# A change to a kernel

A Trainium2 kernel in raw Bass. Each change is traced through the code before it is run; then its result is given, and at the end why.

## The inputs

From the reference program:

~~~python
kernel_name = 'mk_gps_d1_gnn_r32_6d92fe'
~~~

The reference program's inputs, by name, type and shape:

~~~text
x: float32 [625, 1024]
src: int32 [10000]
dst: int32 [10000]
L0_gnn_W: float32 [4, 1024, 256]
L0_gnn_a_l: float32 [4, 256]
L0_gnn_a_r: float32 [4, 256]
L0_mix_w_qkv: float32 [1024, 3072]
L0_mix_w_o: float32 [1024, 1024]
L0_ffn_weight: float32 [1024, 1024]
L0_ffn_bias: float32 [1024]
~~~

## The kernel

This version passes the check below. Parts that the changes do not touch are left out, as marked.

~~~python
import concourse.bass as bass
from concourse import mybir
from contextlib import ExitStack
def gps_layer(nc, x, edges, a_lr, weights, ffn_weights, bias, out):
    f32, f32r, bf16 = mybir.dt.float32, mybir.dt.float32r, mybir.dt.bfloat16
    f16, i16, i32, fp8 = mybir.dt.float16, mybir.dt.int16, mybir.dt.int32, mybir.dt.float8e4
    ALU, ACT = mybir.AluOpType, mybir.ActivationFunctionType
    AX = mybir.AxisListType
    ds = bass.ds
    N, D = x.shape
    P = 125
    NT = N // P
    KT = D // 128
    HEADS, F = 4, 256
    CH = 512
    DK, PAIR = 64, 128
    NPAIR = D // PAIR
    HP = NPAIR // 2
    E = edges.shape[1]
    ET = E // P
    SEG = ET // NT
    QUAD = 4
    HALF = (N + 1) // 2 + 1
    NPAD = 2 * ((N + 1) // 2)
    BASE = 4096
    GROUP_SEGS = [(0, 1), (2, 3), (4,)]
    NG = len(GROUP_SEGS)
    assert max(len(g) for g in GROUP_SEGS) * SEG * P < BASE and NT * P == N and ET * P == E
    MAGIC = 12582912.0
    NEG = -1.0e38
    NEG_FLOOR = -4.0e37
    SLOPE, LN_EPS, DEN_EPS = 0.2, 1e-5, 1e-6
    Z_CH, KV_CH, Q_CH = 2, 4, 2
    RQ = (Z_CH + KV_CH) * KT
    UPS = 2 * NT
    NU = D // CH * KT
    ctx = ExitStack()
    with ctx:
        base = (nc.sbuf_base + 31) // 32 * 32
        AREA = 60480
        RAW, WHI, WLO = 126016, 134208, 142400
        KVO, CNT, MSK, ELB, GAT = 150592, 154752, 161024, 167296, 172320
        PHI, TERN, TMP, FRAW, IOTA, END = 174752, 184992, 193184, 203424, 207520, 208800
        ctx.enter_context(nc.sbuf_tensor("arena", [128, END], mybir.dt.uint8))
        def at(name, shape, dtype, offset):
            return nc.alloc_sbuf_tensor_at(name, shape, dtype, offset=base + offset)
        def sb(name, shape, dtype=f32):
            return ctx.enter_context(nc.sbuf_tensor(name, shape, dtype))
        x_sb = at("x_sb", [P, NT, D], f32, 0)
        act_hi = at("act_hi", [128, KT, N], f32r, 20480)
        act_lo = at("act_lo", [128, KT, N], f32r, 40480)
        z_hi = at("z_hi", [P, NT, D], f32r, AREA)
        z_lo = at("z_lo", [P, NT, D], f32r, AREA + 20480)
        k_sb = at("k_sb", [P, NT, CH], f32, AREA + 40960)
        v_sb = at("v_sb", [P, NT, HP, PAIR + 1], f32, AREA + 51200)
        onehot_dst = at("onehot_dst", [P, SEG, NPAD], bf16, AREA)
        onehot_src = at("onehot_src", [P, SEG, HALF], bf16, AREA + 20032)
        csum = at("csum", [P, NT, HALF], f32, AREA + 32768)
        row_t_sb = at("row_t_sb", [128, 2, 4, P], f32, AREA + 40960)
        alr = at("alr", [P, 2, D], f32, AREA + 48512)
        edge_i = at("edge_i", [P, 2, ET], i32, AREA + 56704)
        half_i = at("half_i", [P, 2, ET], i32, AREA + 57344)
        dst_f = at("dst_f", [P, ET], f32, AREA + 57984)
        src_half = at("src_half", [P, ET], f32, AREA + 58304)
        src_worth = at("src_worth", [P, ET], f32, AREA + 58624)
        wo_hi = at("wo_hi", [128, KT, D], f32r, AREA)
        wo_lo = at("wo_lo", [128, KT, D], f32r, AREA + 32768)
        w_raw = at("w_raw", [128, QUAD, CH], f32, RAW)
        w_hi = at("w_hi", [128, QUAD, CH], f32r, WHI)
# ... lines 70 to 87 left out
        f_raw = at("f_raw", [128, 2, CH], f32, FRAW)
        above = at("above", [128, 2, CH], fp8, IOTA)
        bias_sb = at("bias_sb", [P, D], f32, PHI)
        quant_t = at("quant_t", [128, 2, KT, 128], bf16, PHI + 4096)
        tmp = at("tmp", [P, NT, CH], f32, TMP)
        unpack = at("unpack", [P, NT, HALF], f32, TMP)
        rows = at("rows", [P, 2, D], f32, TMP)
        iota = at("iota", [P, NPAD], f16, IOTA)
        ident = sb("ident", [128, 128])
        ones = sb("ones", [128, 128])
        zeros = sb("zeros", [P, P], f16)
        bn = sb("bn", [P, 2, 6])
        mv = sb("mv", [P, NT, 2])
        ln = sb("ln", [P, NT, 9])
        elr = sb("elr", [P, NT, 2 * HEADS])
        sm = sb("sm", [P, UPS, 6])
        ssum = sb("ssum", [P, UPS])
        rsum = sb("rsum", [P, UPS])
        den = sb("den", [P, 2, 2 * NPAIR])
        amax = sb("amax", [P, NT + 1])
        gmax = sb("gmax", [1, 1])
        abs_sum = sb("abs_sum", [128, NU + 1])
        scales = sb("scales", [128, 8])
        ps = ctx.enter_context(nc.psum_tensor("ps", [128, 8, 512], f32))
        pt_ps = ps[:, 5:7, :].rearrange("p b (c q) -> p (b c) q", q=128)
        AGG = 7
        def sem(name):
            return ctx.enter_context(nc.semaphore(name))
        edges_in, alr_in, bias_in = sem("edges_in"), sem("alr_in"), sem("bias_in")
        row_t_in = sem("row_t_in")
        x_in = [sem(f"x_in{t}") for t in range(NT)]
        raw_in = [sem(f"raw_in{s}") for s in range(QUAD)]
# ... lines 120 to 123 left out
        oh_ready, oh_used = sem("oh_ready"), sem("oh_used")
        count_done = sem("count_done")
        bank_free = sem("bank_free")
        ln_a, ln_std = sem("ln_a"), sem("ln_std")
# ... lines 128 to 149 left out
        wo_done, x1, centred_in = sem("wo_done"), sem("x1"), sem("centred_in")
# ... lines 151 to 154 left out
        LNS = 10
        ELS = 4
        EL0 = 1 + Z_CH * NT * ELS
        QT_STEP = 2 * KT - NT
        TERN_FIRST = 6
        NUNIT = HEADS * NT
        UNIT_STEPS = [5, 6, 7, 9, 10, 11, 12, 13, 14, 15]
        EL_STEP = 3
        def unit(u):
            return u // NT, u % NT
        def stream_q(i):
            return RQ + i if i < QUAD else RQ + QUAD + 2 * (i - QUAD) + 1
        def stream_o(i):
            return RQ + QUAD + 2 * i if i < NU - QUAD else RQ + NU + i
        NSTREAM = RQ + 2 * NU
        EARLY = RQ + QUAD
        block = ctx.enter_context(nc.Block())
        @block.sync
        def _(sp):
            sp.dma_start(edge_i[:], edges.rearrange("a (p t) -> p a t", p=P)).then_inc(edges_in, 16)
            for t in range(NT):
                sp.dma_start(x_sb[:, t, :], x[t * P:(t + 1) * P, :]).then_inc(x_in[t], 16)
                if t < QUAD:
                    sp.dma_start(w_raw[:, t, :], weights[t]).then_inc(raw_in[t], 16)
            sp.dma_start(alr[:], bass.AP(a_lr.tensor, 0, [[0, P], [1, 2 * D]])).then_inc(alr_in, 16)
            def load_quad(q):
                for s in range(QUAD):
                    sp.wait_ge(w_ready, q * QUAD + (s + 1 - QUAD))
                    sp.dma_start(w_raw[:, s, :], weights[ds(q * QUAD + s, 1)].rearrange("a p n -> p (a n)"))\
                      .then_inc(raw_in[s], 16)
            for s in range(2):
                sp.dma_start(f_raw[:, s, :], ffn_weights[s]).then_inc(f_in[s], 16)
            with sp.Fori(1, NU // 2) as h:
                for s in range(2):
                    sp.wait_ge(f_abs, h * 2 + (s - 1))
                    sp.dma_start(f_raw[:, s, :], ffn_weights[ds(h * 2 + s, 1)].rearrange("a p n -> p (a n)"))\
                      .then_inc(f_in[s], 16)
            for s in range(2):
                sp.wait_ge(f_abs, NU + s - 1)
                sp.dma_start(f_raw[:, s, :], ffn_weights[s]).then_inc(f_in[s], 16)
            QA = EARLY // QUAD + 1
            with sp.Fori(1, QA) as q:
                load_quad(q)
            with sp.Fori(QA, NSTREAM // QUAD) as q:
                load_quad(q)
                for s in range(2):
                    u = (q - QA) * 2 + (s + 2)
                    sp.wait_ge(f_tern, u - 1)
                    sp.dma_start(f_raw[:, s, :], ffn_weights[ds(u, 1)].rearrange("a p n -> p (a n)"))\
                      .then_inc(f_in[s], 16)
            for u in range(2 + 2 * (NSTREAM // QUAD - QA), NU):
                sp.wait_ge(f_tern, u - 1)
                sp.dma_start(f_raw[:, u % 2, :], ffn_weights[u]).then_inc(f_in[u % 2], 16)
            sp.wait_ge(qt_done, 2 * NT)
            sp.dma_start(bias_sb[:], bass.AP(bias.tensor, 0, [[0, P], [1, D]])).then_inc(bias_in, 16)
            for t in range(NT):
                for c in range(2):
                    sp.wait_ge(y_ready, 2 * t + c + 1)
                    sp.dma_start(out[t * P:(t + 1) * P, c * CH:(c + 1) * CH],
                                 x_sb[:, t, c * CH:(c + 1) * CH]).then_inc(stored, 16)
            sp.wait_ge(stored, 16 * 2 * NT)
        @block.gpsimd
        def _(pool):
            pool.iota(iota[:], [[1, NPAD]], base=0, channel_multiplier=0,
                      allow_small_or_imprecise_dtypes=True).then_inc(consts, 1)
            pool.memset(zeros[:], 0.0).then_inc(consts, 1)
            pool.memset(ones[:], 1.0).then_inc(consts, 1)
            pool.memset(ident[:], 0.0).then_inc(consts, 1)
            pool.wait_ge(consts, 4)
            pool.affine_select(out=ident[:], in_=ident[:], compare_op=ALU.not_equal, fill=1.0, base=0,
                               pattern=[[-1, 128]], channel_multiplier=1).then_inc(consts, 1)
            pool.memset(kv_blocks[:], 0.0).then_inc(kv_zero, 1)
            def lo_quad(q):
                for s in range(QUAD):
                    pool.wait_ge(w_hi_ready, q * QUAD + (s + 1))
                    pool.tensor_tensor(w_lo[:, s, :], w_raw[:, s, :], w_hi[:, s, :].bitcast(f32),
                                       ALU.subtract).then_inc(w_ready, 1)
            lo_quad(0)
            for t in range(NT):
                for b in range(2):
                    pool.wait_ge(row_t_in, 2 * t + b + 1)
                    sl = (slice(None), slice(4 * b, 4 * b + 4), slice(t * P, (t + 1) * P))
                    pool.tensor_tensor(act_lo[sl], row_t_sb[:, b, :, :], act_hi[sl].bitcast(f32),
                                       ALU.subtract).then_inc(act_ready, 1)
            with pool.Fori(1, EARLY // QUAD) as q:
                lo_quad(q)
            def lo_q(i):
                pool.wait_ge(w_hi_ready, stream_q(i) + 1)
                pool.tensor_tensor(w_lo[:, i % QUAD, :], w_raw[:, stream_q(i) % QUAD, :],
                                   w_hi[:, i % QUAD, :].bitcast(f32), ALU.subtract).then_inc(w_ready, 1)
            def lo_o(i):
                c, k = i // KT, i % KT
                pool.wait_ge(w_hi_ready, stream_o(i) + 1)
                pool.tensor_tensor(wo_lo[:, k, c * CH:(c + 1) * CH], w_raw[:, stream_o(i) % QUAD, :],
                                   wo_hi[:, k, c * CH:(c + 1) * CH].bitcast(f32),
                                   ALU.subtract).then_inc(w_ready, 1)
            for i in range(NU):
                lo_o(i)
                if i + QUAD < NU:
                    lo_q(i + QUAD)
            pool.wait_ge(bias_in, 16)
            for t in range(NT):
                pool.wait_ge(centred_in, t + 1)
                pool.tensor_tensor(x_sb[:, t, :], x_sb[:, t, :], bias_sb[:], ALU.add).then_inc(biased, 1)
        @block.scalar
        def _(act):
            def hi_unit(slot):
                act.activation(w_hi[:, slot, :], w_raw[:, slot, :], ACT.Copy).then_inc(w_hi_ready, 1)
            def row(t):
                act.wait_ge(ln_a, LNS * t + 5)
                act.activation(ln[:, t, 1:2], ln[:, t, 0:1], ACT.Sqrt).then_inc(ln_std, 1)
                if t >= 2:
                    act.wait_ge(row_t, 2 * (t - 1))
                act.activation(rows[:, t % 2, :], x_sb[:, t, :], ACT.Identity, bias=ln[:, t, 7:8]).then_inc(row_mid, 1)
                act.wait_ge(row_mid, t + 1)
                act.wait_ge(ln_a, LNS * (t + 1))
                act.activation(rows[:, t % 2, :], rows[:, t % 2, :], ACT.Identity, scale=ln[:, t, 6:7])\
                   .then_inc(row_ready, 1)
            def split_rows(t):
                for b in range(2):
                    src = pt_ps[:, 4 * b:4 * b + 4, :P]
                    act.wait_ge(row_t, 2 * t + b + 1)
                    act.activation(act_hi[:, 4 * b:4 * b + 4, t * P:(t + 1) * P], src, ACT.Copy)
                    if t >= 1:
                        act.wait_ge(act_ready, 2 * (t - 1) + b + 1)
                    act.activation(row_t_sb[:, b, :, :], src, ACT.Copy).then_inc(row_t_in, 1)
            def copy_counts(g):
                for nt in range(NT):
                    act.wait_ge(count_done, g * NT + nt + 1)
                    act.activation(packed[:, g, nt, :], ps[:P, nt, :HALF], ACT.Copy).then_inc(bank_free, 1)
            def abs_of(us):
                for u in us:
                    act.wait_ge(f_in[u % 2], 16 * (u // 2 + 1))
                    act.activation(f_raw[:, u % 2, :], f_raw[:, u % 2, :], ACT.Abs,
                                   accum_out=abs_sum[:, u:u + 1]).then_inc(f_abs, 1)
            for s in range(QUAD):
                act.wait_ge(raw_in[s], 16)
                hi_unit(s)
            row(0)
            split_rows(0)
            row(1)
            abs_of(range(0, 4))
            copy_counts(0)
            split_rows(1)
            row(2)
            abs_of(range(4, 10))
            split_rows(2)
            row(3)
            row(4)
            abs_of(range(10, NU))
            copy_counts(1)
            split_rows(3)
            split_rows(4)
            copy_counts(2)
            def step_split(ci, k, q):
                s = k % QUAD
                act.wait_ge(raw_in[s], q * 16 + 16)
                if k < KT - 1:
                    act.wait_ge(w_used, ci * (KT - 1) + (k + 1))
                else:
                    act.wait_ge(proj_done, ci * NT + NT)
                hi_unit(s)
            with act.Fori(0, Z_CH) as c:
                for k in range(KT - 1):
                    step_split(c, k, c * 2 + (k // QUAD + 1))
# ... lines 320 to 324 left out
                for nt in range(NT):
                    act.wait_ge(bank_free, (c + NG) * NT + (nt + 1))
                    act.activation(z_hi[:, nt, ds(c * CH, CH)], tmp[:, nt, :], ACT.Copy).then_inc(z_hi_ready, 1)
            def phi(dst, ci, round_, between=None):
                def exp(nt):
                    act.wait_ge(kq_min, round_ * NT + (nt + 1))
                    act.activation(dst[:, nt, :], dst[:, nt, :], ACT.Exp).then_inc(kq_exp, 1)
# ... lines 332 to 340 left out
            def exps_of(u, un):
                b = u % 2
                act.wait_ge(st, un * 6 + 6)
                act.wait_ge(pr, un * 2 + 1)
                act.activation(exp_a[:], score[:, b, :], ACT.Exp, bias=sm[:, u, 2:3]).then_inc(exps, 1)
                act.activation(exp_b[:], score[:, b, :], ACT.Exp, bias=sm[:, u, 3:4], scale=SLOPE).then_inc(exps, 1)
# ... lines 347 to 361 left out
                    def split():
                        ci = j * 2 + (Z_CH + g // KT)
                        step_split(ci, g % KT, ci * 2 + (g % KT // QUAD + 1))
# ... lines 365 to 377 left out
            def hi_at(dst, pos):
                act.wait_ge(raw_in[pos % QUAD], 16 * (pos // QUAD + 1))
                act.activation(dst, w_raw[:, pos % QUAD, :], ACT.Copy).then_inc(w_hi_ready, 1)
            def hi_q(i):
                ci, k = Z_CH + KV_CH + i // KT, i % KT
                if i + QUAD < NU:
                    if k < KT - 1:
                        act.wait_ge(w_used, ci * (KT - 1) + k + 1)
                    else:
                        act.wait_ge(proj_done, ci * NT + NT)
                    hi_at(w_hi[:, i % QUAD, :], stream_q(i + QUAD))
            def copy_q_t(i):
                c, t = i // NT, i % NT
                act.wait_ge(qt_done, i + 1)
                act.activation(q_t[:, HP * c:HP * c + HP, t * P:(t + 1) * P],
                               pt_ps[:, 4 * (i % 2):4 * (i % 2) + 4, :P], ACT.Copy).then_inc(qt_free, 1)
# ... lines 394 to 406 left out
            def second_ln(t):
                act.wait_ge(x1, X1S * t + 7)
                act.activation(centred[:, t, :], x_sb[:, t, :], ACT.Identity, bias=ln[:, t, 7:8]).then_inc(centred_in, 1)
                act.activation(ln[:, t, 1:2], ln[:, t, 0:1], ACT.Sqrt).then_inc(ln_std, 1)
            for t in range(NT):
                for b in range(2):
# ... lines 413 to 417 left out
                    second_ln(t - 1)
            second_ln(NT - 1)
            for t in range(NT):
                for b in range(2):
                    act.wait_ge(quant_ps, 2 * t + b + 1)
                    if t >= 2:
                        act.wait_ge(ffn_done, 2 * (t - 1))
                    act.activation(quant_t[:, t % 2, 4 * b:4 * b + 4, :P],
                                   ps[:, 6 + b, :].rearrange("p (c q) -> p c q", q=128)[:, :, :P],
                                   ACT.Copy, bias=-MAGIC).then_inc(quant_ready, 1)
        @block.vector
        def _(dve):
            def rstd(t, signal, n):
                c = ln[:, t, :]
                dve.reciprocal(c[:, 2:3], c[:, 1:2]).then_inc(signal, 1)
                dve.wait_ge(signal, n + 1)
                dve.tensor_tensor(c[:, 3:4], c[:, 2:3], c[:, 2:3], ALU.mult).then_inc(signal, 1)
                dve.wait_ge(signal, n + 2)
                dve.tensor_tensor(c[:, 4:5], c[:, 3:4], c[:, 0:1], ALU.mult).then_inc(signal, 1)
                dve.wait_ge(signal, n + 3)
                dve.tensor_scalar(c[:, 5:6], c[:, 4:5], -0.5, 1.5, ALU.mult, ALU.add).then_inc(signal, 1)
                dve.wait_ge(signal, n + 4)
                dve.tensor_tensor(c[:, 6:7], c[:, 5:6], c[:, 2:3], ALU.mult).then_inc(signal, 1)
                dve.wait_ge(signal, n + 5)
            dve.wait_ge(edges_in, 16)
            dve.tensor_copy(dst_f[:], edge_i[:, 1, :]).then_inc(idx, 1)
            dve.tensor_scalar(half_i[:, 0, :], edge_i[:, 0, :], 1, None, ALU.arith_shift_right).then_inc(idx, 1)
            dve.tensor_scalar(half_i[:, 1, :], edge_i[:, 0, :], 1, None, ALU.bitwise_and).then_inc(idx, 1)
            dve.wait_ge(idx, 3)
            dve.tensor_copy(src_half[:], half_i[:, 0, :]).then_inc(idx, 1)
            dve.tensor_scalar(src_worth[:], half_i[:, 1, :], float(BASE - 1), 1.0, ALU.mult, ALU.add).then_inc(idx, 1)
            dve.wait_ge(idx, 5)
            dve.wait_ge(consts, 5)
            def onehots(n):
                with dve.Fori(n * SEG // QUAD, (n + 1) * SEG // QUAD) as q:
                    slot = (q - n * SEG // QUAD) * QUAD
                    for s in range(QUAD):
                        dve.wait_ge(oh_used, q * QUAD + (s + 1))
                        dve.tensor_scalar(onehot_dst[:, ds(slot + s, 1), :].rearrange("p a n -> p (a n)"), iota[:], dst_f[:, ds(q * QUAD + s, 1)], None,
                                          ALU.is_equal).then_inc(oh_ready, 1)
                        dve.tensor_scalar(onehot_src[:, ds(slot + s, 1), :].rearrange("p a n -> p (a n)"), iota[:, :HALF], src_half[:, ds(q * QUAD + s, 1)],
                                          src_worth[:, ds(q * QUAD + s, 1)], ALU.is_equal, ALU.mult)\
                           .then_inc(oh_ready, 1)
            def statistics(n):
                dve.wait_ge(x_in[n], 16)
                for h in range(2):
                    dve.bn_stats(bn[:, h, :], x_sb[:, n, h * CH:(h + 1) * CH]).then_inc(ln_a, 1)
                dve.wait_ge(ln_a, LNS * n + 2)
                dve.bn_aggr(mv[:, n, :], bn[:].rearrange("p a b -> p (a b)")).then_inc(ln_a, 1)
                dve.wait_ge(ln_a, LNS * n + 3)
                dve.tensor_scalar(ln[:, n, 0:1], mv[:, n, 1:2], LN_EPS, None, ALU.add).then_inc(ln_a, 1)
                dve.tensor_scalar(ln[:, n, 7:8], mv[:, n, 0:1], -1.0, None, ALU.mult).then_inc(ln_a, 1)
                dve.wait_ge(ln_std, n + 1)
                rstd(n, ln_a, LNS * n + 5)
            for n in range(NT - 1):
                onehots(n)
                statistics(n)
            statistics(NT - 1)
            onehots(NT - 1)
            dve.wait_ge(f_abs, NU)
            dve.reduce_sum(abs_sum[:, NU:NU + 1], abs_sum[:, :NU], axis=AX.X).then_inc(fscale, 1)
            dve.wait_ge(row_t, 2 * NT)
            ups = 0
            dve.wait_ge(bank_free, NG * NT)
            for g in range(NG):
                pk, un, cs = packed[:, g, :, :], unpack[:], csum[:]
                dve.tensor_scalar(un, pk, -BASE / 2.0 + 48.0, 1.0 / BASE, ALU.add, ALU.mult).then_inc(up, 1)
                ups += 1
                dve.wait_ge(up, ups)
                dve.tensor_scalar(un, un, MAGIC, MAGIC, ALU.add, ALU.subtract).then_inc(up, 1)
                ups += 1
                dve.wait_ge(up, ups)
                dve.scalar_tensor_tensor(pk, un, -float(BASE), pk, ALU.mult, ALU.add).then_inc(up, 1)
                if g == 0:
                    dve.tensor_copy(cs, un).then_inc(up, 1)
                elif g < NG - 1:
                    dve.tensor_tensor(cs, cs, un, ALU.add).then_inc(up, 1)
                else:
                    dve.tensor_tensor(counts[:, :, 1:NPAD:2], cs[:, :, :NPAD // 2], un[:, :, :NPAD // 2],
                                      ALU.add).then_inc(up, 1)
                ups += 2
                dve.wait_ge(up, ups)
            for g in range(1, NG - 1):
                dve.tensor_tensor(packed[:, 0, :, :], packed[:, 0, :, :], packed[:, g, :, :], ALU.add).then_inc(up, 1)
                ups += 1
                dve.wait_ge(up, ups)
            dve.tensor_tensor(counts[:, :, 0:NPAD:2], packed[:, 0, :, :NPAD // 2],
                              packed[:, NG - 1, :, :NPAD // 2], ALU.add).then_inc(up, 1)
            ups += 1
            dve.wait_ge(up, ups)
            dve.tensor_scalar(no_edge[:], counts[:], 0.0, NEG, ALU.is_equal, ALU.mult).then_inc(up, 1)
            ups += 1
            dve.wait_ge(up, ups)
# ... lines 511 to 513 left out
            with dve.Fori(0, Z_CH) as c:
                for nt in range(NT):
                    for a in range(2):
                        for side in range(2):
# ... lines 518 to 520 left out
                            dve.scalar_tensor_tensor(
                                out=junk[:], in0=tmp[:, nt, a * F:(a + 1) * F], scalar=1.0,
                                in1=alr[:, side, ds(c * CH + a * F, F)], op0=ALU.mult, op1=ALU.mult,
                                accum_out=elr[:, nt, ds(c * 2 + (side * HEADS + a), 1)]).then_inc(el, 1)
                    dve.wait_ge(el, (c * NT + nt) * ELS + (ELS + 1))
                    dve.wait_ge(z_hi_ready, c * NT + (nt + 1))
                    dve.tensor_tensor(z_lo[:, nt, ds(c * CH, CH)], tmp[:, nt, :],
                                      z_hi[:, nt, ds(c * CH, CH)].bitcast(f32), ALU.subtract).then_inc(z_used, 1)
            dve.wait_ge(z_used, (1 + Z_CH) * NT)
            dve.wait_ge(fs_ps, 1)
            dve.tensor_scalar(scales[:, 0:1], ps[:, 7, 0:1], 1.0 / (D * D), None, ALU.mult).then_inc(fscale, 1)
            dve.wait_ge(fscale, 2)
            dve.tensor_scalar(scales[:, 1:2], scales[:, 0:1], 0.5, None, ALU.mult).then_inc(fscale, 1)
            dve.tensor_scalar(scales[:, 2:3], scales[:, 0:1], -0.5, None, ALU.mult).then_inc(fscale, 1)
            dve.wait_ge(fscale, 4)
            dve.sem_inc(kq_ready, NT)
            dve.memset(v_sb[:, :, :, PAIR:PAIR + 1], 1.0).then_inc(ones_v, 1)
            dve.sem_inc(pr, 1)
            def phi(dst, round_, ci):
                def end(nt):
                    dve.wait_ge(kq_exp, round_ * NT + (nt + 1))
                    dve.scalar_tensor_tensor(dst[:, nt, :], tmp[:, nt, :], 1.0, dst[:, nt, :],
                                             ALU.add, ALU.max).then_inc(kq_ready, 1)
                for nt in range(NT):
                    dve.wait_ge(bank_free, (ci + NG) * NT + (nt + 1))
                    dve.tensor_scalar(dst[:, nt, :], tmp[:, nt, :], 0.0, None, ALU.min).then_inc(kq_min, 1)
                    if nt >= 1:
                        end(nt - 1)
                end(NT - 1)
# ... lines 550 to 568 left out
            def probs(u, j):
                a, dt = unit(u)
                un = j * UPS + u
                dve.wait_ge(exps, un * 2 + 2)
                dve.tensor_tensor(exp_a[:], exp_a[:], exp_b[:], ALU.max).then_inc(pr, 1)
                dve.wait_ge(pr, un * 2 + 2)
                dve.tensor_tensor_reduce(out=prob[:, u % 2, :], in0=exp_a[:], in1=counts[:, dt, :N], scale=1.0,
                                         scalar=0.0, op0=ALU.mult, op1=ALU.add,
                                         accum_out=ssum[:, u:u + 1]).then_inc(pr, 1)
            def take(u, j):
                un = j * UPS + u
                dve.wait_ge(pt_hi_ready, un + 1)
                dve.tensor_tensor(pt_lo[:], pt_ps[:P, 0:NT, :P], pt_hi[:].bitcast(f32),
                                  ALU.subtract).then_inc(pt_ready, 1)
            def add_gat(u, j):
                a, dt = unit(u)
                un = j * UPS + u
                dve.tensor_scalar(rsum[:, u:u + 1], ssum[:, u:u + 1], 1e-30, None, ALU.max).then_inc(rs, 1)
                dve.wait_ge(rs, un * 2 + 1)
                dve.reciprocal(rsum[:, u:u + 1], rsum[:, u:u + 1]).then_inc(rs, 1)
                dve.wait_ge(rs, un * 2 + 2)
                dve.wait_ge(agg_done, un + 2)
                cols = ds(j * 2 * F + a * F, F)
                dve.scalar_tensor_tensor(x_sb[:, dt, cols], ps[:P, AGG, :F], rsum[:, u:u + 1],
                                         x_sb[:, dt, cols], ALU.mult, ALU.add).then_inc(agg_free, 1)
# ... lines 594 to 622 left out
            def ternary(u):
                b, c, k = u % 2, u // KT, u % KT
                dve.wait_ge(f_in[b], 16 * ((NU + u) // 2 + 1))
                if u >= 2:
                    dve.wait_ge(f_tern, u - 1)
                dve.tensor_scalar(above[:, b, :], f_raw[:, b, :], scales[:, 1:2], None, ALU.is_gt,
                                  saturate=False).then_inc(f_above, 1)
                dve.wait_ge(f_above, u + 1)
                dve.scalar_tensor_tensor(tern[:, k, c * CH:(c + 1) * CH], f_raw[:, b, :], scales[:, 2:3],
                                         above[:, b, :], ALU.is_lt, ALU.subtract,
                                         saturate=False).then_inc(f_tern, 1)
            for u in range(TERN_FIRST):
                ternary(u)
# ... lines 636 to 639 left out
            PB = [3, 3, 2]
            def attention(t):
                for b, n in enumerate(PB):
                    dve.wait_ge(num_done, 3 * t + b + 1)
                    src = ps[:P, 5 + b, :n * (PAIR + 2)].rearrange("p (r f) -> p r f", f=PAIR + 2)
                    dve.tensor_scalar(den[:, t % 2, 6 * b:6 * b + 2 * n].rearrange("p (r h) -> p r h", h=2),
                                      src[:, :, PAIR:PAIR + 2], DEN_EPS, None, ALU.add).then_inc(at_v, 1)
                dve.wait_ge(at_v, 4 * t + 3)
                dve.reciprocal(den[:, t % 2, :], den[:, t % 2, :]).then_inc(at_v, 1)
                dve.wait_ge(at_v, 4 * t + 4)
                if t >= 2:
                    dve.wait_ge(attn_t, 2 * (t - 1))
                for b, n in enumerate(PB):
                    for h in range(2):
                        src = ps[:P, 5 + b, :n * (PAIR + 2)].rearrange("p (r f) -> p r f", f=PAIR + 2)
                        dst = rows[:, t % 2, 3 * b * PAIR:(3 * b + n) * PAIR].rearrange("p (r f) -> p r f", f=PAIR)
                        dv = den[:, t % 2, 6 * b:6 * b + 2 * n].rearrange("p (r h) -> p r h", h=2)
                        dve.tensor_tensor(dst[:, :, h * DK:(h + 1) * DK], src[:, :, h * DK:(h + 1) * DK],
                                          dv[:, :, h:h + 1].broadcast_to([P, n, DK]), ALU.mult).then_inc(attn_ready, 1)
            def attn_split(t):
                for b in range(2):
                    dve.wait_ge(attn_hi, 2 * t + b + 1)
                    sl = (slice(None), slice(4 * b, 4 * b + 4), slice(t * P, (t + 1) * P))
                    dve.tensor_tensor(act_lo[sl], ps[:, 4 + b, :].rearrange("p (c q) -> p c q", q=128)[:, :, :P],
                                      act_hi[sl].bitcast(f32), ALU.subtract).then_inc(attn_lo, 1)
            def second_ln(t):
                n = X1S * t
                for c in range(2):
                    dve.wait_ge(wo_done, 2 * t + c + 1)
                    dve.tensor_tensor(x_sb[:, t, c * CH:(c + 1) * CH], ps[:P, 2 * (t % 2) + c, :],
                                      x_sb[:, t, c * CH:(c + 1) * CH], ALU.add).then_inc(x1, 1)
                dve.wait_ge(x1, n + 2)
                for h in range(2):
                    dve.bn_stats(bn[:, h, :], x_sb[:, t, h * CH:(h + 1) * CH]).then_inc(x1, 1)
                dve.wait_ge(x1, n + 4)
                dve.bn_aggr(mv[:, t, :], bn[:].rearrange("p a b -> p (a b)")).then_inc(x1, 1)
                dve.wait_ge(x1, n + 5)
                dve.tensor_scalar(ln[:, t, 0:1], mv[:, t, 1:2], LN_EPS, None, ALU.add).then_inc(x1, 1)
                dve.tensor_scalar(ln[:, t, 7:8], mv[:, t, 0:1], -1.0, None, ALU.mult).then_inc(x1, 1)
                dve.wait_ge(centred_in, t + 1)
                dve.tensor_reduce(ln[:, t, 8:9], centred[:, t, :], axis=AX.X, op=ALU.max,
                                  apply_absolute_value=True).then_inc(x1, 1)
                dve.wait_ge(ln_std, NT + t + 1)
                rstd(t, x1, n + 8)
                dve.tensor_tensor(amax[:, t:t + 1], ln[:, t, 8:9], ln[:, t, 6:7], ALU.mult).then_inc(x1, 1)
            dve.wait_ge(kq_ready, 5 * NT)
            attention(0)
            attn_split(0)
            for t in range(NT):
                if t + 1 < NT:
                    attention(t + 1)
                    attn_split(t + 1)
                second_ln(t)
            dve.wait_ge(x1, X1S * NT)
            dve.reduce_max(amax[:, NT:NT + 1], amax[:, :NT], axis=AX.X).then_inc(gm, 1)
            dve.wait_ge(gm_ps, 1)
            dve.reduce_max(gmax[:], ps[0:1, 4, :P], axis=AX.X).then_inc(gm, 1)
            dve.wait_ge(gm_ps, 2)
            dve.tensor_scalar(scales[:P, 3:4], ps[:P, 5, 0:1], 1.0 / 127.0, None, ALU.mult).then_inc(gm, 1)
            dve.wait_ge(gm, 3)
            dve.reciprocal(scales[:P, 4:5], scales[:P, 3:4]).then_inc(quant, 1)
            dve.scalar_tensor_tensor(scales[:P, 5:6], scales[:P, 3:4], -1.0, scales[:P, 0:1],
                                     ALU.mult, ALU.mult).then_inc(quant, 1)
            dve.wait_ge(quant, 2)
            dve.tensor_scalar(ln[:, :, 5], ln[:, :, 6], scales[:P, 4:5], None, ALU.mult).then_inc(quant, 1)
            dve.wait_ge(quant, 3)
            def quantise(t):
                dve.tensor_scalar(rows[:, t % 2, :], centred[:, t, :], ln[:, t, 5:6], 127.0,
                                  ALU.mult, ALU.min).then_inc(quant, 1)
                dve.wait_ge(quant, 3 + 2 * t + 1)
                dve.tensor_scalar(rows[:, t % 2, :], rows[:, t % 2, :], -128.0, MAGIC, ALU.max, ALU.add).then_inc(quant, 1)
            def finish(t):
                dve.wait_ge(biased, t + 1)
                for c in range(2):
                    dve.wait_ge(ffn_done, 2 * t + c + 1)
                    dve.scalar_tensor_tensor(x_sb[:, t, c * CH:(c + 1) * CH], ps[:P, 2 * (t % 2) + c, :],
                                             scales[:P, 5:6], x_sb[:, t, c * CH:(c + 1) * CH],
                                             ALU.mult, ALU.add).then_inc(y_ready, 1)
            quantise(0)
            quantise(1)
# ... lines 720 to 725 left out
        def _(pe):
            def three_pass(dst, a, b, first, last):
                pe.matmul(dst, a[0], b[0], start=first, stop=False)
                pe.matmul(dst, a[0], b[1], start=False, stop=False)
                return pe.matmul(dst, a[1], b[0], start=False, stop=last)
            def row_transposes(n):
                pe.wait_ge(row_ready, n + 1)
                for b in range(2):
                    if n > 0:
                        pe.wait_ge(row_t_in, 2 * (n - 1) + b + 1)
                    for c in range(4):
                        last = pe.transpose(pt_ps[:, 4 * b + c, :P],
                                            rows[:, n % 2, (4 * b + c) * 128:(4 * b + c + 1) * 128], ident[:P, :P])
                    last.then_inc(row_t, 1)
            def count(n, first, end):
                with pe.Fori(first // QUAD, end // QUAD) as q:
                    slot = (q - n * SEG // QUAD) * QUAD
                    for s in range(QUAD):
                        pe.wait_ge(oh_ready, q * (2 * QUAD) + (2 * s + 2))
                        for nt in range(NT):
                            last = pe.matmul(
                                ps[:P, nt, :HALF],
                                onehot_dst[:, ds(slot + s, 1), nt * P:(nt + 1) * P].rearrange("p a n -> p (a n)"),
                                onehot_src[:, ds(slot + s, 1), :].rearrange("p a n -> p (a n)"),
                                start=False, stop=False)
                        last.then_inc(oh_used, 1)
            pe.sem_inc(oh_used, SEG)
            pe.wait_ge(consts, 5)
            for g, segs in enumerate(GROUP_SEGS):
                for nt in range(NT):
                    if g > 0:
                        pe.wait_ge(bank_free, (g - 1) * NT + nt + 1)
                    pe.matmul(ps[:P, nt, :HALF], zeros[:], iota[:, :HALF], start=True, stop=False)
                for n in segs:
                    if n >= 1:
                        row_transposes(n - 1)
                    first, half, end = (n * SEG + h * SEG // 2 for h in range(3))
                    if n < NT - 1:
                        count(n, first, end)
                    else:
                        count(n, first, half)
                        row_transposes(n)
                        count(n, half, end)
                    if n == segs[-1]:
                        for nt in range(NT):
                            pe.matmul(ps[:P, nt, :HALF], zeros[:], iota[:, :HALF], start=False,
                                      stop=True).then_inc(count_done, 1)
            pe.wait_ge(act_ready, 2 * NT)
            def step(ci, k, unit_no, slot):
                pe.wait_ge(w_ready, unit_no)
                for nt in range(NT):
                    if k == 0:
                        pe.wait_ge(bank_free, (ci + NG - 1) * NT + (nt + 1))
                    rws = slice(nt * P, (nt + 1) * P)
                    last = three_pass(ps[:P, nt, :], (act_hi[:, k, rws], act_lo[:, k, rws]),
                                      (w_hi[:, slot, :], w_lo[:, slot, :]), k == 0, k == KT - 1)
                    if k == KT - 1:
                        last.then_inc(proj_done, 1)
                if k < KT - 1:
                    last.then_inc(w_used, 1)
            with pe.Fori(0, Z_CH) as c:
                for k in range(KT):
# ... lines 788 to 794 left out
            with pe.Fori(0, 2) as j:
                for g in range(2 * KT):
                    u = UNIT_STEPS.index(g) if g in UNIT_STEPS else None
                    if u is not None:
# ... lines 799 to 801 left out
                        for s in range(NT):
                            last = pe.transpose(pt_ps[:P, s, :P], prob[:, u % 2, s * P:(s + 1) * P], ident[:P, :P])
                        last.then_inc(pt_done, 1)
                    ci = j * 2 + (Z_CH + g // KT)
                    step(ci, g % KT, ci * KT + (g % KT + 1), g % QUAD)
                    if g == EL_STEP:
                        for a in range(2):
# ... lines 809 to 813 left out
                            for s in range(NT):
                                last = pe.matmul(pt_ps[:P, s, :P], ones[:P, :P], diag[:, a, s, :], start=True, stop=True)
                            last.then_inc(el_ps, 1)
                    if u is not None:
                        pe.wait_ge(pt_ready, un + 1)
                        pe.wait_ge(agg_free, un + 1)
                        cols = ds(j * 2 * F + a * F, F)
                        for s in range(NT):
                            last = three_pass(ps[:P, AGG, :F], (pt_hi[:, s, :], pt_lo[:, s, :]),
                                              (z_hi[:, s, cols], z_lo[:, s, cols]), s == 0, s == NT - 1)
                        last.then_inc(agg_done, 1)
                pe.wait_ge(bank_free, (j * 2 + (Z_CH + 1 + NG)) * NT + NT)
                pe.wait_ge(kq_ready, j * NT + 2 * NT)
                for b in range(2):
                    for r in range(2):
                        pr_ = 2 * b + r
                        for nt in range(NT):
                            last = pe.matmul(ps[:, 5 + b, r * (PAIR + 1):(r + 1) * (PAIR + 1)],
                                             k_sb[:, nt, pr_ * PAIR:(pr_ + 1) * PAIR], v_sb[:, nt, pr_, :],
                                             start=nt == 0, stop=nt == NT - 1)
                    last.then_inc(kv_done, 1)
            def q_transposes(i):
                pe.wait_ge(kq_ready, 3 * NT + i + 1)
                if i >= 2:
                    pe.wait_ge(qt_free, i - 1)
                for r in range(HP):
                    last = pe.transpose(pt_ps[:, 4 * (i % 2) + r, :P], phi_q[:, i % NT, r * 128:(r + 1) * 128],
                                        ident[:P, :P])
                last.then_inc(qt_done, 1)
            for i in range(NU):
                if i == QT_STEP:
# ... lines 845 to 850 left out
            def numerator(t):
                for r in range(NPAIR):
                    b, i = r // 3, r % 3
                    last = pe.matmul(ps[:P, 5 + b, i * (PAIR + 2):(i + 1) * (PAIR + 2)],
                                     q_t[:, r, t * P:(t + 1) * P], kv_blocks[:, r, :], start=True, stop=True)
                    if i == 2 or r == NPAIR - 1:
                        last.then_inc(num_done, 1)
            def attn_transposes(t):
                for b in range(2):
                    pe.wait_ge(attn_ready, 6 * (t + 1))
                    for c in range(4):
                        last = pe.transpose(ps[:, 4 + b, c * 128:c * 128 + P],
                                            rows[:, t % 2, (4 * b + c) * 128:(4 * b + c + 1) * 128], ident[:P, :P])
                    last.then_inc(attn_t, 1)
# ... lines 865 to 889 left out
            def quant_transposes(t):
                pe.wait_ge(quant, 3 + 2 * (t + 1))
                for b in range(2):
                    if t > 0:
                        pe.wait_ge(quant_ready, 2 * (t - 1) + b + 1)
                    for c in range(4):
                        last = pe.transpose(ps[:, 6 + b, c * 128:c * 128 + P],
                                            rows[:, t % 2, (4 * b + c) * 128:(4 * b + c + 1) * 128], ident[:P, :P])
                    last.then_inc(quant_ps, 1)
# ... lines 899 to 911 left out
def _units(w):
    rows, cols = w.shape
    return w.reshape(rows // 128, 128, cols // 512, 512).transpose(2, 0, 1, 3).reshape(-1, 128, 512)
# ... lines 915 to 921 left out
    first = 4
# ... lines 923 to 927 left out
    weights = np.concatenate([z, k[:h], v[:h], k[h:], v[h:], *mixed])
# ... lines 929 to 934 left out
def kernel(x, src, dst, L0_gnn_W, L0_gnn_a_l, L0_gnn_a_r, L0_mix_w_qkv, L0_mix_w_o, L0_ffn_weight, L0_ffn_bias):
# ... lines 936 to 944 left out
    args = [nc.dram_tensor(k, v.shape, mybir.dt.from_np(v.dtype), kind="ExternalInput").ap()
            for k, v in arrays.items()]
    out = nc.dram_tensor("out_0", x.shape, mybir.dt.float32, kind="ExternalOutput").ap()
# ... lines 948 to 951 left out
~~~

## The check

Each version is built for the chip and then run in the instruction-level simulator with its race detector on. The run must end, and the outputs must be finite and agree with the reference within bounds. A version can fail by a data race, a semaphore race, a deadlock, NaN or inf, wrong values, a read of memory that it has not written, or a refusal by the build. The simulator fills memory that was never written with NaN and refuses most reads of bytes that still belong to an earlier tile.

## Change 1, to the kernel above

~~~diff
--- before.py
+++ after.py
@@ -19,6 +19,8 @@
     E = edges.shape[1]
     ET = E // P
     SEG = ET // NT
+    RING = SEG // 2
+    STATS_AT = [1, 2, 3, 4, 8, 9, 10, 11, 12]
     QUAD = 4
     HALF = (N + 1) // 2 + 1
     NPAD = 2 * ((N + 1) // 2)
@@ -53,8 +55,8 @@
         z_lo = at("z_lo", [P, NT, D], f32r, AREA + 20480)
         k_sb = at("k_sb", [P, NT, CH], f32, AREA + 40960)
         v_sb = at("v_sb", [P, NT, HP, PAIR + 1], f32, AREA + 51200)
-        onehot_dst = at("onehot_dst", [P, SEG, NPAD], bf16, AREA)
-        onehot_src = at("onehot_src", [P, SEG, HALF], bf16, AREA + 20032)
+        onehot_dst = at("onehot_dst", [P, RING, NPAD], bf16, AREA)
+        onehot_src = at("onehot_src", [P, RING, HALF], bf16, AREA + 20032)
         csum = at("csum", [P, NT, HALF], f32, AREA + 32768)
         row_t_sb = at("row_t_sb", [128, 2, 4, P], f32, AREA + 40960)
         alr = at("alr", [P, 2, D], f32, AREA + 48512)
@@ -174,8 +176,8 @@
             sp.dma_start(edge_i[:], edges.rearrange("a (p t) -> p a t", p=P)).then_inc(edges_in, 16)
             for t in range(NT):
                 sp.dma_start(x_sb[:, t, :], x[t * P:(t + 1) * P, :]).then_inc(x_in[t], 16)
-                if t < QUAD:
-                    sp.dma_start(w_raw[:, t, :], weights[t]).then_inc(raw_in[t], 16)
+            for s in range(QUAD):
+                sp.dma_start(w_raw[:, s, :], weights[s]).then_inc(raw_in[s], 16)
             sp.dma_start(alr[:], bass.AP(a_lr.tensor, 0, [[0, P], [1, 2 * D]])).then_inc(alr_in, 16)
             def load_quad(q):
                 for s in range(QUAD):
@@ -287,10 +289,10 @@
                     act.wait_ge(f_in[u % 2], 16 * (u // 2 + 1))
                     act.activation(f_raw[:, u % 2, :], f_raw[:, u % 2, :], ACT.Abs,
                                    accum_out=abs_sum[:, u:u + 1]).then_inc(f_abs, 1)
+            row(0)
             for s in range(QUAD):
                 act.wait_ge(raw_in[s], 16)
                 hi_unit(s)
-            row(0)
             split_rows(0)
             row(1)
             abs_of(range(0, 4))
@@ -427,18 +429,19 @@
                                    ACT.Copy, bias=-MAGIC).then_inc(quant_ready, 1)
         @block.vector
         def _(dve):
-            def rstd(t, signal, n):
-                c = ln[:, t, :]
-                dve.reciprocal(c[:, 2:3], c[:, 1:2]).then_inc(signal, 1)
-                dve.wait_ge(signal, n + 1)
-                dve.tensor_tensor(c[:, 3:4], c[:, 2:3], c[:, 2:3], ALU.mult).then_inc(signal, 1)
-                dve.wait_ge(signal, n + 2)
-                dve.tensor_tensor(c[:, 4:5], c[:, 3:4], c[:, 0:1], ALU.mult).then_inc(signal, 1)
-                dve.wait_ge(signal, n + 3)
-                dve.tensor_scalar(c[:, 5:6], c[:, 4:5], -0.5, 1.5, ALU.mult, ALU.add).then_inc(signal, 1)
-                dve.wait_ge(signal, n + 4)
-                dve.tensor_tensor(c[:, 6:7], c[:, 5:6], c[:, 2:3], ALU.mult).then_inc(signal, 1)
-                dve.wait_ge(signal, n + 5)
+            def rstd_step(i, c, signal, n):
+                if i > 0:
+                    dve.wait_ge(signal, n + i)
+                if i == 0:
+                    dve.reciprocal(c[:, 2:3], c[:, 1:2]).then_inc(signal, 1)
+                elif i == 1:
+                    dve.tensor_tensor(c[:, 3:4], c[:, 2:3], c[:, 2:3], ALU.mult).then_inc(signal, 1)
+                elif i == 2:
+                    dve.tensor_tensor(c[:, 4:5], c[:, 3:4], c[:, 0:1], ALU.mult).then_inc(signal, 1)
+                elif i == 3:
+                    dve.tensor_scalar(c[:, 5:6], c[:, 4:5], -0.5, 1.5, ALU.mult, ALU.add).then_inc(signal, 1)
+                else:
+                    dve.tensor_tensor(c[:, 6:7], c[:, 5:6], c[:, 2:3], ALU.mult).then_inc(signal, 1)
             dve.wait_ge(edges_in, 16)
             dve.tensor_copy(dst_f[:], edge_i[:, 1, :]).then_inc(idx, 1)
             dve.tensor_scalar(half_i[:, 0, :], edge_i[:, 0, :], 1, None, ALU.arith_shift_right).then_inc(idx, 1)
@@ -448,32 +451,40 @@
             dve.tensor_scalar(src_worth[:], half_i[:, 1, :], float(BASE - 1), 1.0, ALU.mult, ALU.add).then_inc(idx, 1)
             dve.wait_ge(idx, 5)
             dve.wait_ge(consts, 5)
-            def onehots(n):
-                with dve.Fori(n * SEG // QUAD, (n + 1) * SEG // QUAD) as q:
-                    slot = (q - n * SEG // QUAD) * QUAD
-                    for s in range(QUAD):
-                        dve.wait_ge(oh_used, q * QUAD + (s + 1))
-                        dve.tensor_scalar(onehot_dst[:, ds(slot + s, 1), :].rearrange("p a n -> p (a n)"), iota[:], dst_f[:, ds(q * QUAD + s, 1)], None,
-                                          ALU.is_equal).then_inc(oh_ready, 1)
-                        dve.tensor_scalar(onehot_src[:, ds(slot + s, 1), :].rearrange("p a n -> p (a n)"), iota[:, :HALF], src_half[:, ds(q * QUAD + s, 1)],
-                                          src_worth[:, ds(q * QUAD + s, 1)], ALU.is_equal, ALU.mult)\
-                           .then_inc(oh_ready, 1)
-            def statistics(n):
-                dve.wait_ge(x_in[n], 16)
-                for h in range(2):
-                    dve.bn_stats(bn[:, h, :], x_sb[:, n, h * CH:(h + 1) * CH]).then_inc(ln_a, 1)
-                dve.wait_ge(ln_a, LNS * n + 2)
-                dve.bn_aggr(mv[:, n, :], bn[:].rearrange("p a b -> p (a b)")).then_inc(ln_a, 1)
-                dve.wait_ge(ln_a, LNS * n + 3)
-                dve.tensor_scalar(ln[:, n, 0:1], mv[:, n, 1:2], LN_EPS, None, ALU.add).then_inc(ln_a, 1)
-                dve.tensor_scalar(ln[:, n, 7:8], mv[:, n, 0:1], -1.0, None, ALU.mult).then_inc(ln_a, 1)
-                dve.wait_ge(ln_std, n + 1)
-                rstd(n, ln_a, LNS * n + 5)
-            for n in range(NT - 1):
-                onehots(n)
-                statistics(n)
-            statistics(NT - 1)
-            onehots(NT - 1)
+            def onehots(n, s):
+                dve.wait_ge(oh_used, n * SEG + (s + 1))
+                dve.tensor_scalar(onehot_dst[:, s % RING, :], iota[:], dst_f[:, ds(n * SEG + s, 1)], None,
+                                  ALU.is_equal).then_inc(oh_ready, 1)
+                dve.tensor_scalar(onehot_src[:, s % RING, :], iota[:, :HALF], src_half[:, ds(n * SEG + s, 1)],
+                                  src_worth[:, ds(n * SEG + s, 1)], ALU.is_equal, ALU.mult).then_inc(oh_ready, 1)
+            def statistics(n, step):
+                row = x_sb[:, ds(n, 1), :].rearrange("p a d -> p (a d)")
+                c = ln[:, ds(n, 1), :].rearrange("p a d -> p (a d)")
+                m = mv[:, ds(n, 1), :].rearrange("p a d -> p (a d)")
+                if step < 2:
+                    dve.bn_stats(bn[:, step, :], row[:, step * CH:(step + 1) * CH]).then_inc(ln_a, 1)
+                elif step == 2:
+                    dve.wait_ge(ln_a, n * LNS + 2)
+                    dve.bn_aggr(m, bn[:].rearrange("p a b -> p (a b)")).then_inc(ln_a, 1)
+                elif step == 3:
+                    dve.wait_ge(ln_a, n * LNS + 3)
+                    dve.tensor_scalar(c[:, 0:1], m[:, 1:2], LN_EPS, None, ALU.add).then_inc(ln_a, 1)
+                    dve.tensor_scalar(c[:, 7:8], m[:, 0:1], -1.0, None, ALU.mult).then_inc(ln_a, 1)
+                else:
+                    if step == 4:
+                        dve.wait_ge(ln_std, n + 1)
+                    rstd_step(step - 4, c, ln_a, n * LNS + 5)
+            def segment(n, arrived):
+                for s in range(SEG):
+                    onehots(n, s)
+                    if s in STATS_AT:
+                        if s == STATS_AT[0]:
+                            for t in arrived:
+                                dve.wait_ge(x_in[t], 16)
+                        statistics(n, STATS_AT.index(s))
+            segment(0, [0])
+            with dve.Fori(1, NT) as n:
+                segment(n, range(1, NT))
             dve.wait_ge(f_abs, NU)
             dve.reduce_sum(abs_sum[:, NU:NU + 1], abs_sum[:, :NU], axis=AX.X).then_inc(fscale, 1)
             dve.wait_ge(row_t, 2 * NT)
@@ -680,7 +691,9 @@
                 dve.tensor_reduce(ln[:, t, 8:9], centred[:, t, :], axis=AX.X, op=ALU.max,
                                   apply_absolute_value=True).then_inc(x1, 1)
                 dve.wait_ge(ln_std, NT + t + 1)
-                rstd(t, x1, n + 8)
+                for i in range(5):
+                    rstd_step(i, ln[:, t, :], x1, n + 8)
+                dve.wait_ge(x1, n + 13)
                 dve.tensor_tensor(amax[:, t:t + 1], ln[:, t, 8:9], ln[:, t, 6:7], ALU.mult).then_inc(x1, 1)
             dve.wait_ge(kq_ready, 5 * NT)
             attention(0)
@@ -737,19 +750,15 @@
                         last = pe.transpose(pt_ps[:, 4 * b + c, :P],
                                             rows[:, n % 2, (4 * b + c) * 128:(4 * b + c + 1) * 128], ident[:P, :P])
                     last.then_inc(row_t, 1)
-            def count(n, first, end):
-                with pe.Fori(first // QUAD, end // QUAD) as q:
-                    slot = (q - n * SEG // QUAD) * QUAD
-                    for s in range(QUAD):
-                        pe.wait_ge(oh_ready, q * (2 * QUAD) + (2 * s + 2))
+            def count(half, end):
+                with pe.Fori(half, end) as q:
+                    for s in range(RING):
+                        pe.wait_ge(oh_ready, q * (2 * RING) + (2 * s + 2))
                         for nt in range(NT):
-                            last = pe.matmul(
-                                ps[:P, nt, :HALF],
-                                onehot_dst[:, ds(slot + s, 1), nt * P:(nt + 1) * P].rearrange("p a n -> p (a n)"),
-                                onehot_src[:, ds(slot + s, 1), :].rearrange("p a n -> p (a n)"),
-                                start=False, stop=False)
+                            last = pe.matmul(ps[:P, nt, :HALF], onehot_dst[:, s, nt * P:(nt + 1) * P],
+                                             onehot_src[:, s, :], start=False, stop=False)
                         last.then_inc(oh_used, 1)
-            pe.sem_inc(oh_used, SEG)
+            pe.sem_inc(oh_used, RING)
             pe.wait_ge(consts, 5)
             for g, segs in enumerate(GROUP_SEGS):
                 for nt in range(NT):
@@ -759,13 +768,12 @@
                 for n in segs:
                     if n >= 1:
                         row_transposes(n - 1)
-                    first, half, end = (n * SEG + h * SEG // 2 for h in range(3))
                     if n < NT - 1:
-                        count(n, first, end)
+                        count(2 * n, 2 * n + 2)
                     else:
-                        count(n, first, half)
+                        count(2 * n, 2 * n + 1)
                         row_transposes(n)
-                        count(n, half, end)
+                        count(2 * n + 1, 2 * n + 2)
                     if n == segs[-1]:
                         for nt in range(NT):
                             pe.matmul(ps[:P, nt, :HALF], zeros[:], iota[:, :HALF], start=False,
~~~

### Trace

1. Hunks in order.
- Constants: `RING = SEG // 2` and `STATS_AT` with nine entries.
- SBUF: `onehot_dst` and `onehot_src` take RING slots instead of SEG, at the same offsets.
- sync: all five x rows load first, then the four `w_raw` slots (`x_in`, `raw_in`).
- scalar: `row(0)` moves ahead of the first four `hi_unit` calls.
- vector: `rstd` becomes `rstd_step`; `onehots` works one slot at a time; `statistics` works one step at a time; `segment` interleaves them, with segment 0 unrolled and 1 to 4 in a `Fori` (`oh_used`, `oh_ready`, `ln_a`, `ln_std`, `x_in`).
- vector `second_ln`: five `rstd_step` calls and an explicit wait on `x1`.
- tensor: `count(half, end)` loops over rings of 8 slots; `pe.sem_inc(oh_used, RING)`.
- tensor: the calls to `count` are given in half-segments.

2. Sizes. `x_sb` spans 20480 bytes, so with D = 1024 NT is 5. `act_hi` spans 20000 bytes, so N = 625. Then HALF = 314 and NPAD = 626. `edge_i` spans 640 bytes, giving ET = 80, SEG = 16 and RING = 8. The old `onehot_dst` was 16*1252 = 20032 bytes, which agrees with the offset of `onehot_src`. The new arrays need 10016 and 5024 bytes, so they fit where they stand.

3. Do ring slots get overwritten while a matmul still reads them? `onehots(n, s)` waits `oh_used >= n*16 + s + 1`, and PE starts the semaphore at 8. For n=0, s=8 the wait is 9, met once the first slot's last matmul has finished. For n=1, s=0 it is 17, which needs 9 counted slots, so slot 8 (ring slot 0) is finished. On PE, `q*(2*RING) + (2*s+2)` gives 2 at q=0, s=0; 18 at q=1, s=0; 160 at q=9, s=7. The vector engine makes 2 increments per slot, 160 in all. Reuse is guarded by `dve.wait_ge(oh_used, n * SEG + (s + 1))`.

4. Does `statistics` still count ten per row? Steps 0 and 1 give 2, step 2 gives 1, step 3 gives 2, and steps 4 to 8 give 5: LNS = 10. The internal waits are n*10+2, +3, then `rstd_step` with base n*10+5 plus i, which gives +6 to +9. Step 4 waits `ln_std >= n+1` before the reciprocal, so it reads what Sqrt wrote. The overwrite of `bn` by the next segment follows waits that cover `bn_aggr`. In `second_ln` the removed closing wait returns as `dve.wait_ge(x1, n + 13)`, equal to the old (n+8)+5.

5. Are rows read before they arrive? Segment 0 waits `x_in[0]`; each trip of the loop waits `x_in[1..4]` before step 0. Those DMAs are issued without any wait in front of them, so nothing blocks there.

6. `row(0)` before `hi_unit`: can it block? It needs `ln_a` 5, then 10. The last step of row 0 is at s=12, after `onehots(0, 12)` waiting `oh_used` 13. PE in group 0 waits only for `consts` 5, runs its zero matmuls, then `count(0, 2)`. So `oh_used` reaches 24 with nothing from the scalar engine but the Sqrt of `row(0)` itself, which needs only `ln_a` 5, and row 0's statistics finish. This one is safe.

7. The ring is now shorter than a segment, so the later half of each segment's one-hots depends on PE having started that segment, and the statistics steps 4 to 8 sit at s = 8 to 12. Can PE's start of a segment depend on those same statistics? Each segment is run.
- Segment 1: s=8 waits `oh_used` 25. PE first does `row_transposes(0)`, needing `row_ready` 1, already coming from segment 0. Then `count(2, 4)` advances. `row(1)` on scalar runs after `split_rows(0)`; `ln_std` 2 comes and `ln_a` reaches 20.
- Segment 2: s=8 waits 41. PE group 1 first waits `bank_free` 1 to 5, from `copy_counts(0)`. On scalar that stands after `row(1)`, which needs `ln_a` 20, given in segment 1, and `abs_of(range(0, 4))`, fed by sync. `row(2)` comes after it. No cycle.
- Segment 3: s=8 waits 57. It is in the same group, so there is no bank wait; PE needs `row_transposes(2)`, from `row(2)`, whose `ln_a` 30 was given in segment 2. No cycle.

8. Segment 4 is first in group 2 and opens with another bank wait. PE executes `pe.wait_ge(bank_free, (g - 1) * NT + nt + 1)` with g=2, values 6 to 10, before `row_transposes(3)` and `count(8, 9)`. Increments 6 to 10 come from `copy_counts(1)` on scalar. The scalar order is `row(3)`, `row(4)`, `abs_of(range(10, NU))`, `copy_counts(1)`. So `row(4)` must finish first.

9. What does `row(4)` need? First `act.wait_ge(ln_a, LNS * t + 5)` = 45, reached at segment 4, s=4: `onehots` there waits 64+5 = 69, while `oh_used` is 8 + 64 = 72 after segments 0 to 3. Sqrt then raises `ln_std` to 5. Next comes `act.wait_ge(row_t, 6)`, met by `row_transposes(2)`. Then `act.wait_ge(ln_a, LNS * (t + 1))` = 50. The increments 46 to 50 are statistics steps 4 to 8, at s = 8 to 12 of segment 4.

10. Can the vector engine reach s=8 of segment 4? s=5, 6, 7 wait 70, 71, 72, which are met. s=8 begins with `onehots(4, 8)`, waiting 73. `oh_used` stays at 72 until PE counts the first slot of segment 4. PE stands at `bank_free` >= 6, scalar stands in `row(4)` at `ln_a` >= 50, and vector stands at `oh_used` >= 73 with `ln_a` at 45. Each waits on the next.

11. Does another increment break the cycle? `oh_used` is raised only by the initial `sem_inc` and by `count`. `bank_free` from `copy_counts(0)` totals 5; the later scalar increments lie after `copy_counts(1)` in program order. The group-2 wait for bank 0 asks for 6. In the earlier code `statistics(NT - 1)` ran before `onehots(NT - 1)`, and a full-segment ring let 16 slots be filled without PE, so row 4 was free of the bank wait. That no longer holds.

12. Remaining places: the first matmuls of a group still clear their banks with `start=True`, and the dynamic slices with `ds(n, 1)` use the same form as existing operands on the vector engine. Nothing there is met before the stall.

13. Weighing: arithmetic, slot reuse and row arrival hold. The three-engine cycle in segment 4 rests on fixed queue orders and counts, so it occurs on every schedule. The forecast is that the run stops with vector at `oh_used` 73, scalar at `ln_a` 50 and PE at `bank_free` 6.

Verdict before the run: it deadlocks (chance of passing: 3 in 100).

### Result

The version deadlocked.

~~~text
DeadlockException: Deadlock detected!
simulate(): machine quiescent with 31 timeline(s) still parked — deadlock:
  core 0 I-312: parked on SemWait { wait: SyncWait { sync_type: semaphore, id: 103, ant_name: Some("row_t_in"), wait_mode: sem_ge_imm, wait_value: Some(7), wait_reg: None }, receive_overhead_ns: 35 }
  core 0 I-3498: parked on SemWait { wait: SyncWait { sync_type: semaphore, id: 121, ant_name: Some("bank_free"), wait_mode: sem_ge_imm, wait_value: Some(6), wait_reg: None }, receive_overhead_ns: 29 }
  core 0 I-505: parked on SemWait { wait: SyncWait { sync_type: semaphore, id: 122, ant_name: Some("ln_a"), wait_mode: sem_ge_imm, wait_value: Some(50), wait_reg: None }, receive_overhead_ns: 8 }
[cut]
~~~

## Trying a fix

Steps 8 to 10 already found this cycle. In the message, `bank_free` 6 is the tensor engine's wait at the opening of group 2, `ln_a` 50 is the scalar engine's wait in `row(4)`, and `row_t_in` 7 is Pool's wait, downstream at t=3. The rest is cut.

~~~diff
--- before.py
+++ after.py
@@ -303,7 +303,7 @@
             split_rows(2)
             row(3)
+            copy_counts(1)
             row(4)
             abs_of(range(10, NU))
-            copy_counts(1)
             split_rows(3)
             split_rows(4)
~~~

`copy_counts(1)` waits `count_done` 6 to 10, which need segments 2 and 3 and nothing of row 4. `bank_free` then reaches 10, `row_transposes(3)` finds `row_ready` 4, and `count(8, 9)` raises `oh_used` to 80. That passes 73 to 77, so `ln_a` reaches 50 before `row_transposes(4)` needs `row(4)`. Every count keeps its total. The risk is a race or fault that the stall hid, including one through the left-out placement of `packed`; it looks small. Chance of passing: 88 in 100.

The patched version passed the check.

The pass confirms the cycle and the order that removes it; the patched version was not run on a chip. The patch cures the fault and keeps the ring and the interleaving. It gives up the old place of `abs_of(range(10, NU))`, which stood behind `row(4)` and now stands behind `copy_counts(1)` as well. The code shows another order: `abs_of(range(10, NU))`, `copy_counts(1)`, `row(4)`, since `abs_of` needs nothing from either.

## Why change 1 failed

The rule comes from the code: a wait cannot be met by an increment queued behind another wait of the same cycle. Before the change, `statistics(NT - 1)` ran ahead of `onehots(NT - 1)`, so `row(4)` before `copy_counts(1)` was harmless. The Trainium skill's page on debugging hangs names unsatisfiable semaphore waits as a cause of hangs, so a chip would hang too.

The trace in hindsight. Step 10 decided it, built on steps 8 and 9, and all three hold. The failing run's message confirms the tensor and scalar waits; the vector wait rests on the code, whose counts force it. That run stopped in segment 4 and did not settle the clean closings of ring reuse and row counts. The patched version ran past that point and passed with them unchanged. No step of the cycle rested on left-out lines. The last sentence of step 12 is false as written: the clearing matmuls of groups 0 and 1 and the `ds(n, 1)` slices of segments 1 to 3 are reached before the stall. The forecast did not rest on it.

To carry over. When a ring is shortened or work is put behind its slot waits, follow each increment that now stands behind such a wait to its waiter on other engines. Check that no release which that same slot wait needs is queued behind that waiter, and do so for every segment and group.
